# A change to a kernel

A Trainium2 kernel in Tile for eight cores. Each change is traced through the code before it is run; then its result is given, and at the end why.

## The inputs

From the reference program:

~~~python
kernel_name = 'mk_conv_seq_d2_conv_nchw256_57440d'
~~~

The reference program's inputs, by name, type and shape, before any split over the cores:

~~~text
x: bfloat16 [4, 256, 64, 64]
L0_conv_q_weight: bfloat16 [32, 256]
L0_conv_k_weight: bfloat16 [32, 256]
L0_conv_v_weight: bfloat16 [256, 256]
L0_conv_gamma: bfloat16 [1]
L1_conv_wf: bfloat16 [32, 256]
L1_conv_bf: bfloat16 [32]
L1_conv_wg: bfloat16 [32, 256]
L1_conv_bg: bfloat16 [32]
L1_conv_wh: bfloat16 [32, 256]
L1_conv_bh: bfloat16 [32]
L1_conv_wv: bfloat16 [256, 32]
L1_conv_bv: bfloat16 [256]
L1_conv_gamma: bfloat16 [1]
~~~

## The kernel

This version passes the check below.

~~~python
import concourse.bass as bass
import concourse.tile as tile
from concourse import mybir
from concourse.masks import make_identity
from concourse.libnrt import (
    PhysicalAddress,
    get_dma_mask_from_physical,
    logical_to_physical_core_id,
)
F32 = mybir.dt.float32
BF16 = mybir.dt.bfloat16
F16 = mybir.dt.float16
AF = mybir.ActivationFunctionType
OP = mybir.AluOpType
AX = mybir.AxisListType
ET = mybir.EngineType
HALF = 2048
QC = 256
NCH = HALF // QC
MS = 4096.0
PIECE = 512
def input_shard_spec():
    return {"x": (("core_a", "core_b"), None, None, None)}
def kernel(tc, ins, outs):
    nc = tc.nc
    out = outs[0].rearrange("b (t p) h w -> p b t (h w)", p=128)
    x = ins["x"].rearrange("b (t p) h w -> p (b t) (h w)", p=128)
    import contextlib
    with contextlib.ExitStack() as es:
        const = es.enter_context(tc.sbuf_pool(name="const", bufs=1))
        work = es.enter_context(tc.sbuf_pool(name="work", bufs=2))
        ppool = es.enter_context(tc.sbuf_pool(name="pp", bufs=4))
        ps_s = es.enter_context(tc.psum_pool(name="ps_s", bufs=2))
        ps_a = es.enter_context(tc.psum_pool(name="ps_a", bufs=1))
        ps_m = es.enter_context(tc.psum_pool(name="ps_m", bufs=2))
        pid = nc.sync.partition_id()
        half = pid % 2
        xsb = const.tile([128, 2, 2 * HALF], BF16, name="xsb")
        qk_nat = const.tile([64, 256], BF16, name="qk_nat")
        fgh_nat = const.tile([96, 256], BF16, name="fgh_nat")
        wv_nat = const.tile([128, 2, 256], BF16, name="wv_nat")
        wv1_nat = const.tile([128, 2, 32], BF16, name="wv1_nat")
        nc.scalar.dma_start(out=qk_nat[0:32], in_=ins["L0_conv_q_weight"][:, :])
        nc.scalar.dma_start(out=qk_nat[32:64], in_=ins["L0_conv_k_weight"][:, :])
        nc.scalar.dma_start(
            out=wv_nat[:],
            in_=ins["L0_conv_v_weight"][:, :].rearrange("(t p) c -> p t c", p=128),
        )
        for i, w in enumerate(["wf", "wg", "wh"]):
            nc.scalar.dma_start(
                out=fgh_nat[32 * i : 32 * i + 32], in_=ins["L1_conv_" + w][:, :]
            )
        nc.scalar.dma_start(
            out=wv1_nat[:],
            in_=ins["L1_conv_wv"][:, :].rearrange("(t p) c -> p t c", p=128),
        )
        for h, off in ((0, half * HALF), (1, (1 - half) * HALF)):
            for j in range(2):
                nc.sync.dma_start(
                    out=xsb[:, :, h * HALF + j * 1024 : h * HALF + (j + 1) * 1024],
                    in_=x[:, :, bass.ds(off + j * 1024, 1024)],
                )
        gam0 = const.tile([128, 1], BF16, name="gam0")
        gam1 = const.tile([128, 1], BF16, name="gam1")
        nc.gpsimd.dma_start(
            out=gam0[:], in_=ins["L0_conv_gamma"][:].unsqueeze(0).to_broadcast([128, 1])
        )
        nc.gpsimd.dma_start(
            out=gam1[:], in_=ins["L1_conv_gamma"][:].unsqueeze(0).to_broadcast([128, 1])
        )
        bcol = const.tile([128, 4], BF16, name="bcol")
        nc.gpsimd.memset(bcol[:], 0.0)
        nc.gpsimd.dma_start(out=bcol[0:32, 0:1], in_=ins["L1_conv_bf"][:].unsqueeze(1))
        nc.gpsimd.dma_start(out=bcol[64:96, 0:1], in_=ins["L1_conv_bf"][:].unsqueeze(1))
        nc.gpsimd.dma_start(out=bcol[0:32, 1:2], in_=ins["L1_conv_bg"][:].unsqueeze(1))
        nc.gpsimd.dma_start(out=bcol[0:32, 2:3], in_=ins["L1_conv_bh"][:].unsqueeze(1))
        bv_row = const.tile([1, 256], BF16, name="bv_row")
        nc.gpsimd.dma_start(out=bv_row[:], in_=ins["L1_conv_bv"][:].unsqueeze(0))
        identb = const.tile([128, 128], BF16, name="identb")
        identh = const.tile([128, 128], F16, name="identh")
        make_identity(nc, identb[:])
        make_identity(nc, identh[:])
        gam = const.tile([128, 2], F32, name="gam")
        nc.vector.tensor_copy(gam[:, 0:1], gam0[:])
        nc.vector.tensor_copy(gam[:, 1:2], gam1[:])
        bias = const.tile([128, 3], F32, name="bias")
        nc.vector.tensor_copy(bias[:, 0:2], bcol[:, 0:2])
        nc.vector.memset(bias[:, 2:3], 0.0)
        nc.vector.memset(bias[32:33, 1:3], MS)
        nc.vector.memset(bias[96:97, 2:3], MS)
        bh = const.tile([32, 1], BF16, name="bh")
        nc.vector.tensor_copy(bh[:], bcol[0:32, 2:3])
        flag_i = const.tile([1, 1], mybir.dt.int32, name="flag_i")
        ident1 = const.tile([128, 128], F32, name="ident1")
        nc.vector.tensor_copy(ident1[:], identb[:])
        ones = const.tile([128, 1], BF16, name="ones")
        nc.vector.memset(ones[:], 1.0)
        wq = const.tile([128, 2, 128], BF16, name="wq")
        wk = const.tile([128, 2, 192], BF16, name="wk")
        wf = const.tile([128, 2, 128], BF16, name="wf")
        wg = const.tile([128, 2, 128], BF16, name="wg")
        wh = const.tile([128, 2, 32], BF16, name="wh")
        wvT = const.tile([128, 2, 256], BF16, name="wvT")
        wv1 = const.tile([33, 256], F16, name="wv1")
        wv1b = const.tile([32, 256], BF16, name="wv1b")
        qa = const.tile([128, HALF], F16, name="qa")
        ka = const.tile([128, HALF], F16, name="ka")
        sq = const.tile([128, 2, HALF], BF16, name="sq")
        va = const.tile([128, 32, 258], F16, name="va")
        fa = const.tile([128, HALF], F16, name="fa")
        ga = const.tile([128, HALF], F16, name="ga")
        ha = const.tile([128, 32, 34], F16, name="ha")
        y16 = const.tile([128, 2, HALF], F16, name="y16")
        mxall = const.tile([128, 16, 8], F32, name="mxall")
        mx0 = const.tile([128, 16, 8], F32, name="mx0")
        mcol = [const.tile([128, 2, 128], F16, name=f"mcol{i}") for i in range(2)]
        gbuf = const.tile([128, 4, 8, 2, PIECE], BF16, name="gbuf")
        for t in (wq, wk, wf, wg):
            nc.vector.memset(t[:], 0.0)
        nc.gpsimd.memset(va[:, :, 256:257], 1.0)
        for t in mcol:
            nc.gpsimd.memset(t[:], 0.0)
        nc.gpsimd.memset(ga[64:128, :], 0.0)
        nc.gpsimd.memset(ga[96:97, :], MS)
        nc.gpsimd.memset(ha[:, :, 32:34], 1.0)
        def clamp_copy(eng, dst, src):
            eng(dst, src)
        def wt_qk():
            pt = ps_m.tile([128, 2, 64], BF16, name="pt", tag="ms")
            for c in range(2):
                nc.tensor.transpose(
                    pt[:, c, :], qk_nat[:, c * 128 : c * 128 + 128], identb[0:64, 0:64]
                )
            nc.vector.tensor_copy(wq[:, :, 0:32], pt[:, :, 0:32])
            nc.vector.tensor_copy(wq[:, :, 64:96], pt[:, :, 0:32])
            nc.vector.tensor_copy(wk[:, :, 64:96], pt[:, :, 32:64])
        def wt_v():
            pt = ps_m.tile([128, 2, 256], BF16, name="pt", tag="ms")
            for c in range(2):
                for o in range(2):
                    nc.tensor.transpose(
                        pt[:, c, o * 128 : o * 128 + 128],
                        wv_nat[:, o, c * 128 : c * 128 + 128],
                        identb[:],
                    )
            nc.vector.tensor_copy(wvT[:], pt[:])
        def wt_l1():
            pt = ps_m.tile([128, 2, 96], BF16, name="pt", tag="ms")
            for c in range(2):
                nc.tensor.transpose(
                    pt[:, c, :], fgh_nat[:, c * 128 : c * 128 + 128], identb[0:96, 0:96]
                )
            nc.vector.tensor_copy(wf[:, :, 0:32], pt[:, :, 0:32])
            nc.vector.tensor_copy(wf[:, :, 64:96], pt[:, :, 0:32])
            nc.vector.tensor_copy(wg[:, :, 0:32], pt[:, :, 32:64])
            nc.vector.tensor_copy(wh[:], pt[:, :, 64:96])
            pt = ps_m.tile([32, 256], BF16, name="pt", tag="ms")
            for c in range(2):
                nc.tensor.transpose(pt[:, c * 128 : c * 128 + 128], wv1_nat[:, c, :], identb[:])
            nc.vector.tensor_copy(wv1[0:32, :], pt[:])
            nc.vector.tensor_copy(wv1b[:], pt[:])
            pb = ps_m.tile([1, 256], F32, name="pb", tag="ms")
            nc.tensor.matmul(pb[:], bh[:], wv1b[:], start=True, stop=True)
            nc.vector.tensor_tensor(wv1[32:33, :], pb[:], bv_row[:], OP.add)
        def proj_q(j):
            js = slice(j * 512, j * 512 + 512)
            pq = ps_s.tile([128, 512], F32, name="pq", tag="s")
            for c in range(2):
                nc.tensor.matmul(pq[:], wq[:, c, :], xsb[:, c, js], start=(c == 0), stop=(c == 1))
            nc.vector.tensor_copy(qa[:, js], pq[:])
            nc.vector.tensor_tensor(sq[:, 0, js], qa[:, js], qa[:, js], OP.mult)
        def proj_k(j):
            js = slice(j * 512, j * 512 + 512)
            pk = ps_s.tile([128, 512], F32, name="pk", tag="s")
            for h in range(2):
                for c in range(2):
                    nc.tensor.matmul(
                        pk[:],
                        wk[:, c, 64:192] if h == 0 else wk[:, c, 0:128],
                        xsb[:, c, h * HALF + j * 512 : h * HALF + j * 512 + 512],
                        start=(h == 0 and c == 0), stop=(h == 1 and c == 1),
                    )
            nc.scalar.activation(ka[:, js], pk[:], AF.Identity, bias=bias[:, 2:3])
            nc.vector.tensor_tensor(sq[:, 1, js], ka[:, js], ka[:, js], OP.mult)
        vorder = [t for j in range(16) for t in (j, 16 + j)]
        def proj_v(i):
            pv = ps_m.tile([128, 2, 256], F32, name="pv", tag="ms")
            t0, t1 = vorder[2 * i], vorder[2 * i + 1]
            for k, t in enumerate((t0, t1)):
                for c in range(2):
                    nc.tensor.matmul(
                        pv[:, k, :], xsb[:, c, t * 128 : t * 128 + 128], wvT[:, c, :],
                        start=(c == 0), stop=(c == 1),
                    )
            eng = nc.vector.tensor_copy if i % 2 else nc.scalar.copy
            eng(va[:, bass.ds(t0, 2, step=16), 0:256], pv[:])
        def norms1():
            pn = ps_a.tile([128, 2, 16], F32, name="pn", tag="acc0")
            pn2 = ps_a.tile([128, 16], F32, name="pn2", tag="acc1")
            for t in range(16):
                ts = slice(t * 128, t * 128 + 128)
                for dst, a, r in ((pn[:, 0], 0, 0), (pn[:, 1], 1, 0), (pn2[:], 1, 64)):
                    nc.tensor.matmul(
                        dst[:, t : t + 1], sq[r : r + 32, a, ts], ones[r : r + 32, :],
                        start=True, stop=True,
                    )
            nm = work.tile([128, 3], F32, name="nm")
            nc.vector.reduce_max(nm[:, 0:2], pn[:], axis=AX.X)
            nc.vector.reduce_max(nm[:, 2:3], pn2[:], axis=AX.X)
            nc.vector.tensor_tensor(nm[:, 1:2], nm[:, 1:2], nm[:, 2:3], OP.max)
            return nm
        def norms2(nm):
            pr = ps_a.tile([1, 2, 128], F32, name="prn", tag="acc1")
            for k in range(2):
                nc.tensor.transpose(pr[:, k, :], nm[:, k : k + 1], ident1[:])
            n2 = work.tile([1, 2], F32, name="n2")
            nc.vector.reduce_max(n2[:], pr[:], axis=AX.X)
            fl = work.tile([1, 1], F32, name="fl")
            nc.vector.tensor_tensor(fl[:], n2[:, 0:1], n2[:, 1:2], OP.mult)
            nc.vector.tensor_scalar(flag_i[:], fl[:], 3600.0, None, OP.is_gt)
        def max_half(qt, kt, mx, t, jk, r):
            pm = ps_m.tile([128, 512], F32, name="pm", tag="ms")
            nc.tensor.matmul(
                pm[:],
                qt[64 * r : 64 * r + 64, t * 128 : t * 128 + 128],
                kt[64 * r : 64 * r + 64, jk * 512 : jk * 512 + 512],
                start=True, stop=True,
            )
            nc.vector.reduce_max(mx[:, t, 2 * jk + r : 2 * jk + r + 1], pm[:], axis=AX.X)
        def max_rows(qt, mx, c):
            mc = mcol[c % 2]
            mm = work.tile([128, 2], F32, name="mm", tag="mm", bufs=2)
            nc.vector.reduce_max(mm[:], mx[:, 2 * c : 2 * c + 2, :], axis=AX.X)
            nc.vector.tensor_scalar(
                mc[:, :, bass.ds(32, 2, step=64)],
                mm[:].unsqueeze(2).to_broadcast([128, 2, 2]),
                -1.0 / MS, None, OP.mult,
            )
        def max_rows2(qt, c):
            mc = mcol[c % 2]
            pr = ps_m.tile([128, 2, 128], F16, name="pr", tag="ms")
            for t in range(2):
                nc.tensor.transpose(pr[:, t, :], mc[:, t, :], identh[:])
            for r in (32, 96):
                nc.vector.tensor_copy(
                    qt[r : r + 1, c * QC : c * QC + QC],
                    pr[r : r + 1, :, :].rearrange("p a b -> p (a b)"),
                )
        stiles, ptiles, accs = {}, {}, {}
        def S(L, c, j):
            qt, kt = ((qa, ka), (fa, ga))[L]
            s = ps_s.tile([128, 2, 2, QC], F32, name="s", tag="s")
            for jj in range(2):
                for r in range(2):
                    k0 = (2 * j + jj) * 128
                    nc.tensor.matmul(
                        s[:, r, jj, :],
                        kt[64 * r : 64 * r + 64, k0 : k0 + 128],
                        qt[64 * r : 64 * r + 64, c * QC : c * QC + QC],
                        start=True, stop=True,
                    )
            p = ppool.tile([128, 2, 2, QC], BF16, name="p", tag="p")
            nc.scalar.activation(p[:], s[:], AF.Exp)
            ptiles[L, c, j] = p
        def PV(L, c, j):
            vt, nv = ((va, 257), (ha, 33))[L]
            if j == 0 and L == 0:
                accs[L, c] = [
                    ps_a.tile([128, nv], F32, name=f"acc{t}", tag=f"acc{t}") for t in range(2)
                ]
            elif j == 0:
                both = ps_a.tile([128, 2, 64], F32, name="both", tag=f"acc{c % 2}")
                accs[L, c] = [both[:, t, 0:nv] for t in range(2)]
            acc, p = accs[L, c], ptiles.pop((L, c, j))
            for t in range(2):
                for r in range(2):
                    for jj in range(2):
                        nc.tensor.matmul(
                            acc[t][:],
                            p[:, r, jj, t * 128 : t * 128 + 128],
                            vt[:, 16 * r + 2 * j + jj, 0:nv],
                            start=(j == 0 and r == 0 and jj == 0 and (L == 0 or t == 0)),
                            stop=(j == 7 and r == 1 and jj == 1),
                            **({} if L == 0 else dict(skip_group_check=True)),
                        )
        def norm_out(L, c):
            acc = accs.pop((L, c))
            nv = (256, 33)[L]
            os = []
            for t in range(2):
                rc = work.tile([128, 1], F32, name="rc", tag="rc", bufs=4)
                nc.vector.reciprocal(rc[:], acc[t][:, 256 - 224 * L : 257 - 224 * L])
                o = work.tile([128, nv], F16, name=f"o{L}", tag=f"o{L}", bufs=4)
                nc.vector.tensor_scalar(
                    o[:], acc[t][:, 0:nv], rc[:], gam[:, L : L + 1], OP.mult, OP.mult
                )
                os.append(o)
            return os
        def y_part(c, os):
            cs = slice(c * QC, c * QC + QC)
            pT = ps_m.tile([128, 2, QC], F16, name="pT", tag="ms")
            for t in range(2):
                for h in range(2):
                    nc.tensor.transpose(
                        pT[:, h, t * 128 : t * 128 + 128],
                        os[t][:, h * 128 : h * 128 + 128], identh[:],
                    )
            nc.vector.tensor_tensor(y16[:, :, cs], pT[:], xsb[:, :, cs], OP.add)
        def fgh_part(c):
            cs = slice(c * QC, c * QC + QC)
            pf = ps_m.tile([128, 2, QC], F32, name="pf", tag="ms")
            for w, k in ((wf, 0), (wg, 1)):
                for h in range(2):
                    nc.tensor.matmul(
                        pf[:, k, :], w[:, h, :], y16[:, h, cs], start=(h == 0), stop=(h == 1)
                    )
            ph = ps_m.tile([128, 2, 32], F32, name="ph", tag="ms")
            for t in range(2):
                for h in range(2):
                    q0 = c * QC + t * 128
                    nc.tensor.matmul(
                        ph[:, t, :], y16[:, h, q0 : q0 + 128], wh[:, h, :],
                        start=(h == 0), stop=(h == 1),
                    )
            nc.vector.tensor_scalar(ga[0:64, cs], pf[0:64, 1, :], bias[0:64, 1:2], None, OP.add)
            nc.vector.tensor_scalar(fa[:, cs], pf[:, 0, :], bias[:, 0:1], None, OP.add)
            nc.vector.tensor_copy(ha[:, 2 * c : 2 * c + 2, 0:32], ph[:])
        order = es.enter_context(
            tc.manual_schedule(engines={ET.PE, ET.Activation, ET.DVE})
        )
        wt_qk()
        for j in (0, 1):
            proj_q(j)
            proj_k(j)
        wt_v()
        for j in (2, 3):
            proj_q(j)
            proj_k(j)
        for i in range(3):
            proj_v(i)
        nm = norms1()
        for i in range(3, 6):
            proj_v(i)
        norms2(nm)
        for i in range(6, 16):
            proj_v(i)
        wt_l1()
        unsafe = nc.values_load(flag_i[:])
        with tc.If(unsafe > 0):
            for c in range(NCH):
                for t in (2 * c, 2 * c + 1):
                    for jk in range(4):
                        for r in range(2):
                            max_half(qa, ka, mx0, t, jk, r)
                max_rows(qa, mx0, c)
                max_rows2(qa, c)
        with tc.collective(
            replica_groups=[list(range(8))], shared_outs=[ga[:], ha[:], gbuf[:]], sems=8
        ) as cc:
            xs, outsem = cc.sems[0:4], cc.sems[4:8]
            def exchange(i):
                gs = slice(i * 512, i * 512 + 512)
                for arm in tc.SwitchCoreId([ET.Pool], n=128):
                    me = arm.pa
                    to = PhysicalAddress.from_phys(me.phys ^ 1)
                    mask = get_dma_mask_from_physical(me.phys, me.phys ^ 1)
                    kw = dict(
                        remote_sem=xs[i], pid=to.pnc, routing_id=to.rid, dma_engine_mask=mask
                    )
                    cc.remote_dma(ga[64:96, gs], ga[0:32, gs], **kw)
                    cc.remote_dma(
                        ha[:, 16 + 4 * i : 20 + 4 * i, :].rearrange("p a b -> p (a b)"),
                        ha[:, 4 * i : 4 * i + 4, :].rearrange("p a b -> p (a b)"),
                        **kw,
                    )
                cc.wait_inc(xs[i], 32, acquire=[ga[64:96, gs], ha[:, 16 + 4 * i : 20 + 4 * i, :]])
            todo = []
            done = set()
            def more(step, tiles, groups):
                for t in tiles:
                    for g in groups:
                        todo.extend((step, t, g, r) for r in range(2))
            S(0, 0, 0)
            S(0, 0, 1)
            pend = None
            for c in range(NCH):
                for j in range(8):
                    PV(0, c, j)
                    if j + 2 < 8:
                        S(0, c, j + 2)
                    elif c + 1 < NCH:
                        S(0, c + 1, j - 6)
                    if pend is not None:
                        if j == 0:
                            y_part(c - 1, pend)
                        elif j == 1:
                            fgh_part(c - 1)
                            pend = None
                            g = c // 2
                            k = 8 * c + j
                            if c % 2 == 0:
                                exchange(g - 1)
                                more(k + 1, range(2 * c - 2, 2 * c), range(g - 1))
                                more(k + 4, range(2 * c), [g - 1])
                            else:
                                more(k + 1, range(2 * c - 2, 2 * c), range(g))
                    if j != 0 or c == 0:
                        for _ in range(2):
                            if todo and todo[0][0] <= 8 * c + j:
                                u = todo.pop(0)[1:]
                                done.add(u)
                                max_half(fa, ga, mxall, *u)
                pend = norm_out(0, c)
            y_part(NCH - 1, pend)
            fgh_part(NCH - 1)
            exchange(3)
            def left(c):
                return [
                    (t, k, r)
                    for k in range(4) for t in (2 * c, 2 * c + 1) for r in range(2)
                    if (t, k, r) not in done
                ]
            def x0_part(os):
                px = ps_m.tile([33, QC], F16, name="px", tag="ms")
                for t in range(2):
                    nc.tensor.transpose(px[:, t * 128 : t * 128 + 128], os[t][:], identh[:])
                x0 = work.tile([33, QC], F16, name="x0", tag="x0")
                nc.vector.tensor_copy(x0[:], px[:])
                return x0
            ots = {}
            def out_part(c, x0):
                i = c // 2
                if c % 2 == 0:
                    ots[i] = work.tile([128, 2, PIECE], BF16, name="ot", tag="ot", bufs=2)
                ot = ots[i]
                po = ps_m.tile([128, 2, QC], F32, name="po", tag="ms")
                for h in range(2):
                    nc.tensor.matmul(
                        po[:, h, :], wv1[:, h * 128 : h * 128 + 128], x0[:], start=True, stop=True
                    )
                o0 = (c % 2) * QC
                nc.vector.tensor_tensor(
                    ot[:, :, o0 : o0 + QC], po[:], y16[:, :, c * QC : c * QC + QC], OP.add
                )
                if c % 2 == 0:
                    return
                nc.sync.dma_start(out=out[:, 0, :, i * PIECE : i * PIECE + PIECE], in_=ot[:])
                for arm in tc.SwitchCoreId([ET.Pool, ET.SP], n=256):
                    lg, node = arm.logical, arm.node_id_4
                    root = logical_to_physical_core_id(lg - lg % 8, node)
                    if lg % 8 == 0:
                        inc = 0
                        for r in range(1, 8):
                            src = logical_to_physical_core_id(lg + r, node)
                            inc += get_dma_mask_from_physical(src, root).bit_count()
                        cc.wait_inc(outsem[i], inc, acquire=[gbuf[:, i]])
                        for r in range(1, 8):
                            n0 = (r % 2) * HALF + i * PIECE
                            nc.sync.dma_start(
                                out=out[:, r // 2, :, n0 : n0 + PIECE], in_=gbuf[:, i, r]
                            )
                    else:
                        to = PhysicalAddress.from_phys(root)
                        cc.remote_dma(
                            gbuf[:, i, lg % 8].rearrange("p a b -> p (a b)"),
                            ot[:].rearrange("p a b -> p (a b)"),
                            remote_sem=outsem[i],
                            pid=to.pnc, routing_id=to.rid,
                            dma_engine_mask=get_dma_mask_from_physical(arm.pa.phys, root),
                        )
            fill, fill_due = [], {}
            for c in range(NCH):
                fill += [lambda u=u: max_half(fa, ga, mxall, *u) for u in left(c)]
                fill.append(lambda c=c: max_rows(fa, mxall, c))
                fill.append(lambda c=c: max_rows2(fa, c))
                if c == 0:
                    for f in fill:
                        f()
                    fill = []
                else:
                    due = len(fill)
                    fill_due[c] = due
            S(1, 0, 0)
            S(1, 0, 1)
            pend = None
            x0 = None
            ndone = 0
            for c in range(NCH):
                for j in range(8):
                    k = 8 * c + j
                    if j + 2 < 8:
                        S(1, c, j + 2)
                    elif c + 1 < NCH:
                        S(1, c + 1, j - 6)
                    PV(1, c, j)
                    if pend is not None and j == 2:
                        x0 = x0_part(pend)
                    elif pend is not None and j == 4:
                        out_part(c - 1, x0)
                        pend = None
                    want = max(
                        [-(-n * (k + 1) // (8 * cc_ - 3)) for cc_, n in fill_due.items() if cc_ > c],
                        default=0,
                    )
                    while ndone < min(want, len(fill)):
                        fill[ndone]()
                        ndone += 1
                pend = norm_out(1, c)
            out_part(NCH - 1, x0_part(pend))
~~~

## The check

Each version is built for the chip and then run in the instruction-level simulator with its race detector on. The run must end, and the outputs must be finite and agree with the reference within bounds. A version can fail by a data race, a semaphore race, a deadlock, NaN or inf, wrong values, a read of memory that it has not written, or a refusal by the build. The simulator fills memory that was never written with NaN and refuses most reads of bytes that still belong to an earlier tile. Tile gives a tile its slot at its first write; tiles of one tag take their slots in the order in which the code first writes them, while other ready work may be reordered; a deadlock over slots is found when the kernel is built. The race detector takes semaphore waits and drains, with what follows from them, as order. Queue order serves between TensorE's matmuls and transposes, except in the row-tile case below; on another engine it does not order a compute instruction's write after an earlier compute instruction's read, whatever the distance. It also counts as data races, when nothing orders them, two engines on one PSUM bank and 32-partition quadrant, reads included; two matmuls from different row tiles of one tiling mode into one bank and quadrant; and two Pool instructions in which different Q7 cores both read or both write the same 16 partitions, the cores being counted from each operand's start partition. A wait on an engine's compute instruction covers its earlier compute instructions. Most reads of SBUF or PSUM bytes last written under another tensor's name are refused, padding included.

## Change 1, to the kernel above

~~~diff
--- before.py
+++ after.py
@@ -31,8 +31,13 @@
         work = es.enter_context(tc.sbuf_pool(name="work", bufs=2))
         ppool = es.enter_context(tc.sbuf_pool(name="pp", bufs=4))
         ps_s = es.enter_context(tc.psum_pool(name="ps_s", bufs=2))
-        ps_a = es.enter_context(tc.psum_pool(name="ps_a", bufs=1))
-        ps_m = es.enter_context(tc.psum_pool(name="ps_m", bufs=2))
+        ps_b = es.enter_context(tc.psum_pool(name="ps_b", bufs=1))
+        scratch = {"tags": [0, 1, 2, 3], "n": 0}
+        def bank(shape, dt, name, tag=None):
+            if tag is None:
+                tag = scratch["tags"][scratch["n"] % len(scratch["tags"])]
+                scratch["n"] += 1
+            return ps_b.tile(shape, dt, name=name, tag=f"b{tag}")
         pid = nc.sync.partition_id()
         half = pid % 2
         xsb = const.tile([128, 2, 2 * HALF], BF16, name="xsb")
@@ -126,7 +131,7 @@
         def clamp_copy(eng, dst, src):
             eng(dst, src)
         def wt_qk():
-            pt = ps_m.tile([128, 2, 64], BF16, name="pt", tag="ms")
+            pt = bank([128, 2, 64], BF16, "pt")
             for c in range(2):
                 nc.tensor.transpose(
                     pt[:, c, :], qk_nat[:, c * 128 : c * 128 + 128], identb[0:64, 0:64]
@@ -135,7 +140,7 @@
             nc.vector.tensor_copy(wq[:, :, 64:96], pt[:, :, 0:32])
             nc.vector.tensor_copy(wk[:, :, 64:96], pt[:, :, 32:64])
         def wt_v():
-            pt = ps_m.tile([128, 2, 256], BF16, name="pt", tag="ms")
+            pt = bank([128, 2, 256], BF16, "pt")
             for c in range(2):
                 for o in range(2):
                     nc.tensor.transpose(
@@ -145,7 +150,7 @@
                     )
             nc.vector.tensor_copy(wvT[:], pt[:])
         def wt_l1():
-            pt = ps_m.tile([128, 2, 96], BF16, name="pt", tag="ms")
+            pt = bank([128, 2, 96], BF16, "pt")
             for c in range(2):
                 nc.tensor.transpose(
                     pt[:, c, :], fgh_nat[:, c * 128 : c * 128 + 128], identb[0:96, 0:96]
@@ -154,12 +159,12 @@
             nc.vector.tensor_copy(wf[:, :, 64:96], pt[:, :, 0:32])
             nc.vector.tensor_copy(wg[:, :, 0:32], pt[:, :, 32:64])
             nc.vector.tensor_copy(wh[:], pt[:, :, 64:96])
-            pt = ps_m.tile([32, 256], BF16, name="pt", tag="ms")
+            pt = bank([32, 256], BF16, "pt")
             for c in range(2):
                 nc.tensor.transpose(pt[:, c * 128 : c * 128 + 128], wv1_nat[:, c, :], identb[:])
             nc.vector.tensor_copy(wv1[0:32, :], pt[:])
             nc.vector.tensor_copy(wv1b[:], pt[:])
-            pb = ps_m.tile([1, 256], F32, name="pb", tag="ms")
+            pb = bank([1, 256], F32, "pb")
             nc.tensor.matmul(pb[:], bh[:], wv1b[:], start=True, stop=True)
             nc.vector.tensor_tensor(wv1[32:33, :], pb[:], bv_row[:], OP.add)
         def proj_q(j):
@@ -184,7 +189,7 @@
             nc.vector.tensor_tensor(sq[:, 1, js], ka[:, js], ka[:, js], OP.mult)
         vorder = [t for j in range(16) for t in (j, 16 + j)]
         def proj_v(i):
-            pv = ps_m.tile([128, 2, 256], F32, name="pv", tag="ms")
+            pv = bank([128, 2, 256], F32, "pv")
             t0, t1 = vorder[2 * i], vorder[2 * i + 1]
             for k, t in enumerate((t0, t1)):
                 for c in range(2):
@@ -195,8 +200,8 @@
             eng = nc.vector.tensor_copy if i % 2 else nc.scalar.copy
             eng(va[:, bass.ds(t0, 2, step=16), 0:256], pv[:])
         def norms1():
-            pn = ps_a.tile([128, 2, 16], F32, name="pn", tag="acc0")
-            pn2 = ps_a.tile([128, 16], F32, name="pn2", tag="acc1")
+            pn = bank([128, 2, 16], F32, "pn")
+            pn2 = bank([128, 16], F32, "pn2")
             for t in range(16):
                 ts = slice(t * 128, t * 128 + 128)
                 for dst, a, r in ((pn[:, 0], 0, 0), (pn[:, 1], 1, 0), (pn2[:], 1, 64)):
@@ -210,7 +215,7 @@
             nc.vector.tensor_tensor(nm[:, 1:2], nm[:, 1:2], nm[:, 2:3], OP.max)
             return nm
         def norms2(nm):
-            pr = ps_a.tile([1, 2, 128], F32, name="prn", tag="acc1")
+            pr = bank([1, 2, 128], F32, "prn")
             for k in range(2):
                 nc.tensor.transpose(pr[:, k, :], nm[:, k : k + 1], ident1[:])
             n2 = work.tile([1, 2], F32, name="n2")
@@ -219,7 +224,7 @@
             nc.vector.tensor_tensor(fl[:], n2[:, 0:1], n2[:, 1:2], OP.mult)
             nc.vector.tensor_scalar(flag_i[:], fl[:], 3600.0, None, OP.is_gt)
         def max_half(qt, kt, mx, t, jk, r):
-            pm = ps_m.tile([128, 512], F32, name="pm", tag="ms")
+            pm = bank([128, 512], F32, "pm")
             nc.tensor.matmul(
                 pm[:],
                 qt[64 * r : 64 * r + 64, t * 128 : t * 128 + 128],
@@ -236,9 +241,9 @@
                 mm[:].unsqueeze(2).to_broadcast([128, 2, 2]),
                 -1.0 / MS, None, OP.mult,
             )
-        def max_rows2(qt, c):
+        def max_rows2(qt, c, tag=None):
             mc = mcol[c % 2]
-            pr = ps_m.tile([128, 2, 128], F16, name="pr", tag="ms")
+            pr = bank([128, 2, 128], F16, "pr", tag)
             for t in range(2):
                 nc.tensor.transpose(pr[:, t, :], mc[:, t, :], identh[:])
             for r in (32, 96):
@@ -266,10 +271,10 @@
             vt, nv = ((va, 257), (ha, 33))[L]
             if j == 0 and L == 0:
                 accs[L, c] = [
-                    ps_a.tile([128, nv], F32, name=f"acc{t}", tag=f"acc{t}") for t in range(2)
+                    bank([128, nv], F32, f"acc{t}", 2 * (c % 2) + t) for t in range(2)
                 ]
             elif j == 0:
-                both = ps_a.tile([128, 2, 64], F32, name="both", tag=f"acc{c % 2}")
+                both = bank([128, 2, 64], F32, "both", c % 2)
                 accs[L, c] = [both[:, t, 0:nv] for t in range(2)]
             acc, p = accs[L, c], ptiles.pop((L, c, j))
             for t in range(2):
@@ -298,7 +303,7 @@
             return os
         def y_part(c, os):
             cs = slice(c * QC, c * QC + QC)
-            pT = ps_m.tile([128, 2, QC], F16, name="pT", tag="ms")
+            pT = bank([128, 2, QC], F16, "pT")
             for t in range(2):
                 for h in range(2):
                     nc.tensor.transpose(
@@ -308,13 +313,13 @@
             nc.vector.tensor_tensor(y16[:, :, cs], pT[:], xsb[:, :, cs], OP.add)
         def fgh_part(c):
             cs = slice(c * QC, c * QC + QC)
-            pf = ps_m.tile([128, 2, QC], F32, name="pf", tag="ms")
+            pf = bank([128, 2, QC], F32, "pf")
             for w, k in ((wf, 0), (wg, 1)):
                 for h in range(2):
                     nc.tensor.matmul(
                         pf[:, k, :], w[:, h, :], y16[:, h, cs], start=(h == 0), stop=(h == 1)
                     )
-            ph = ps_m.tile([128, 2, 32], F32, name="ph", tag="ms")
+            ph = bank([128, 2, 32], F32, "ph")
             for t in range(2):
                 for h in range(2):
                     q0 = c * QC + t * 128
@@ -384,6 +389,7 @@
             S(0, 0, 1)
             pend = None
             for c in range(NCH):
+                scratch["tags"] = [2 - 2 * (c % 2), 3 - 2 * (c % 2)]
                 for j in range(8):
                     PV(0, c, j)
                     if j + 2 < 8:
@@ -391,9 +397,9 @@
                     elif c + 1 < NCH:
                         S(0, c + 1, j - 6)
                     if pend is not None:
-                        if j == 0:
+                        if j == 1:
                             y_part(c - 1, pend)
-                        elif j == 1:
+                        elif j == 2:
                             fgh_part(c - 1)
                             pend = None
                             g = c // 2
@@ -404,7 +410,7 @@
                                 more(k + 4, range(2 * c), [g - 1])
                             else:
                                 more(k + 1, range(2 * c - 2, 2 * c), range(g))
-                    if j != 0 or c == 0:
+                    if j != 0 and j != 1:
                         for _ in range(2):
                             if todo and todo[0][0] <= 8 * c + j:
                                 u = todo.pop(0)[1:]
@@ -420,20 +426,20 @@
                     for k in range(4) for t in (2 * c, 2 * c + 1) for r in range(2)
                     if (t, k, r) not in done
                 ]
-            def x0_part(os):
-                px = ps_m.tile([33, QC], F16, name="px", tag="ms")
+            def x0_part(os, tag):
+                px = bank([33, QC], F16, "px", tag)
                 for t in range(2):
                     nc.tensor.transpose(px[:, t * 128 : t * 128 + 128], os[t][:], identh[:])
                 x0 = work.tile([33, QC], F16, name="x0", tag="x0")
                 nc.vector.tensor_copy(x0[:], px[:])
                 return x0
             ots = {}
-            def out_part(c, x0):
+            def out_part(c, x0, tag):
                 i = c // 2
                 if c % 2 == 0:
                     ots[i] = work.tile([128, 2, PIECE], BF16, name="ot", tag="ot", bufs=2)
                 ot = ots[i]
-                po = ps_m.tile([128, 2, QC], F32, name="po", tag="ms")
+                po = bank([128, 2, QC], F32, "po", tag)
                 for h in range(2):
                     nc.tensor.matmul(
                         po[:, h, :], wv1[:, h * 128 : h * 128 + 128], x0[:], start=True, stop=True
@@ -468,11 +474,16 @@
                             pid=to.pnc, routing_id=to.rid,
                             dma_engine_mask=get_dma_mask_from_physical(arm.pa.phys, root),
                         )
+            scratch["tags"] = [2, 3]
             fill, fill_due = [], {}
             for c in range(NCH):
-                fill += [lambda u=u: max_half(fa, ga, mxall, *u) for u in left(c)]
+                us = left(c)
+                fill += [
+                    lambda p=us[i : i + 2]: [max_half(fa, ga, mxall, *u) for u in p]
+                    for i in range(0, len(us), 2)
+                ]
                 fill.append(lambda c=c: max_rows(fa, mxall, c))
-                fill.append(lambda c=c: max_rows2(fa, c))
+                fill.append(lambda c=c: max_rows2(fa, c, c % 2))
                 if c == 0:
                     for f in fill:
                         f()
@@ -494,9 +505,9 @@
                         S(1, c + 1, j - 6)
                     PV(1, c, j)
                     if pend is not None and j == 2:
-                        x0 = x0_part(pend)
+                        x0 = x0_part(pend, (c + 1) % 2)
                     elif pend is not None and j == 4:
-                        out_part(c - 1, x0)
+                        out_part(c - 1, x0, (c + 1) % 2)
                         pend = None
                     want = max(
                         [-(-n * (k + 1) // (8 * cc_ - 3)) for cc_, n in fill_due.items() if cc_ > c],
@@ -506,4 +517,4 @@
                         fill[ndone]()
                         ndone += 1
                 pend = norm_out(1, c)
-            out_part(NCH - 1, x0_part(pend))
+            out_part(NCH - 1, x0_part(pend, 0), 0)
~~~

### Trace

1. The diff, hunk by hunk.
- Pools: `ps_a` (tags acc0, acc1) and `ps_m` (2 slots of "ms") become `ps_b`, bufs=1, tags b0..b3. `bank()` rotates over `scratch["tags"]` unless a tag is given.
- wt_qk, wt_v, wt_l1, proj_v, norms1, norms2, max_half: scratch by rotation.
- max_rows2: optional pinned tag.
- PV: layer 0 accumulators go to b(2*(c%2)+t); layer 1 `both` goes to b(c%2).
- y_part, fgh_part: rotation.
- Layer 0 loop: scratch is the pair that chunk c does not accumulate in; y_part moves to j=1, fgh_part and exchange to j=2; max_half units run at j=2..7.
- x0_part, out_part: pinned tag argument.
- Layer 1: scratch [2, 3]; max_half fills are emitted in pairs; `max_rows2(fa, c, c % 2)`; x0_part and out_part on `(c + 1) % 2`; the tail uses tag 0.

2. Space. `s` is 2*2*256*4 = 4096 B, two banks, in two slots: 4 banks. b0..b3 are one bank each (the largest tile is 512 fp32 = 2048 B). The total is 8 banks, which is what PSUM has.

3. Prologue. Do pn and pn2 share a bank, given their row tiles 0 and 64? n runs: wt_qk 0, wt_v 1, proj_v 2, 3, 4, pn 5, pn2 6, so b1 and b2. Next are proj_v 7, 8, 9, `prn` 10 (b2, after the reduce of pn2 earlier on DVE), proj_v 11..20, and wt_l1 21, 22, 23. Each reuse follows an already emitted reader. In the If, 17 tiles per c rotate over four tags, each read before its tag returns. Closed.

4. Layer 0. c=0 accumulates in b0, b1; c=1 in b2, b3 with scratch b0, b1. Does y_part(0) at c=1, j=1 meet a live accumulator? `pend = norm_out(0, c)` was emitted at the end of c=0, so the DVE reads of acc0 and acc1 precede it. pT, pf, ph take x, y, x of the pair; ph waits for the y16 add, which is earlier in DVE order. At the next chunk's j=0 the accumulators take the scratch pair, whose last pm was reduced at j=7. The last chunk, c=7, accumulates in b2, b3, and norm_out(0, 7) precedes the layer 1 scratch [2, 3]. No cycle appears.

5. Row tiles: max_half with r=0 and r=1 alternate between the two scratch tags, and reuse of a tag waits for the reduce_max. Different banks, so no TensorE collision. Moving exchange to j=2 keeps it after fgh_part(c-1), which writes the bytes sent; the r=1 units of that group are queued at `k + 4`, after the exchange's wait.

6. Layer 1 has pinned tags, so the emission time of max_rows2 matters: its tag c'%2 equals that of `both` for chunk c'-2. Is it ever emitted inside chunk c'-2? That needs `done`, hence the layer 0 queue:
- c=2, k=18: 8 units at step 22 (tiles 0..3, g0); j=6, 7 take 4.
- c=3, k=26: 4 units at 27 (tiles 4, 5, g0); j=2..5 take 8. Empty.
- c=4, k=34: 4 at 35 (tiles 6, 7, g0), 16 at 38 (tiles 0..7, g1); j=3, 4 take 4, j=6, 7 take 4. 12 remain.
- c=5, k=42: 8 at 43 (tiles 8, 9, g0 and g1); 12 taken, 8 remain.
- c=6, k=50: 8 at 51 (tiles 10, 11), 24 at 54 (tiles 0..11, g2); 12 taken: tiles 8, 9 and tile 10.
- c=7, k=58: 12 more appended at 59; 12 taken: tile 11 (4), then g2 for tiles 0..3 (8).

7. Hence left(c): c=0 and c=1 keep g3 only, 4 units; c=2..5 keep g2 and g3, 8 units; c=6, 7 keep all 16. With pairs plus max_rows and max_rows2, fill entries are 4 for c=1, 6 each for c=2..5, 10 each for c=6, 7. fill for c=0 runs at once and is reset. fill_due: 1:4, 2:10, 3:16, 4:22, 5:28, 6:38, 7:48.

8. `want` takes the maximum over every later chunk of n*(k+1)/(8*cc_-3). Rates: 4/5=0.80, 10/13=0.77, 16/21=0.76, 22/29=0.76, 28/37=0.76, 38/45=0.84, 48/53=0.906. The last chunk therefore drives the pace: want = ceil(48(k+1)/53). The last entry for each c' is its max_rows2:
- c'=1, entry 4: k+1=4, chunk 0, tag 1; `both`(0) is b0. Fine.
- c'=2, entry 10: k+1 > 9.94, k=9, chunk 1, j=1, tag 0; `both`(0) was read by norm_out(1, 0). Fine.
- c'=3, entry 16: k+1 > 16.56, k=16, chunk 2, j=0, tag 1; `both`(1) was read by norm_out(1, 1) just before. Fine.
- c'=4, entry 22: k+1 > 21*53/48 = 23.19, k+1=24, k=23, which is chunk 2, j=7. At that tick 48*24/53 = 21.74, ceiling 22. The tag is 4%2 = 0, and chunk 2's `both` is in b0.

9. Is `both`(2) still needed at that point? The fill loop stands inside the j loop, after `PV(1, c, j)`; `pend = norm_out(1, c)` follows the j loop. So b0 still has readers to come: the reciprocal and tensor_scalar on DVE. `bufs=1` gives b0 a single slot, and `pr` needs it at its first transpose. `manual_schedule` covers PE, Activation and DVE; in code order DVE has the two copies from `pr` before norm_out's reads. The copies wait for the transposes, the transposes wait for the slot, and the slot waits for norm_out's reads, which stand behind the copies. The cycle closes.

10. Could another order open it? The tiles of b0 are first written in code order, and PE and DVE are held to the written order, so nothing lets norm_out pass the copies. The cycle does not depend on data or core.

11. Remaining places. x0_part and out_part at chunk c use the tag of `both`(c-1), already read: x0_part at j=2, out_part at j=4 after px was copied. The tail uses tag 0; `both`(7) is b1 and `both`(6) is read. Lambda defaults bind `p` and `c` at creation. Operand kinds are unchanged.

12. Weighing: no race or bad read was found, and one slot cycle is certain at layer 1, chunk 2, j=7, met when the schedule is built. The forecast is a deadlock over b0.

Verdict before the run: it deadlocks (chance of passing: 4 in 100).

### Result

The version deadlocked.

~~~text
concourse.bass_interp.DeadlockException: Deadlock detected!
Tile pr_4306 (needed by I-4307, InstMatmult from kernel.py::248) is waiting for a slot of tag 'b0' of pool 'ps_b' (bufs=1); all of that tag's slots are held by both_3669.
If the tiles on a line above must be live at the same time, raise bufs= for their tag or give some of them another tag.
Core 0, ins I-4308, InstMatmult from kernel.py::248 deadlocked waiting for instruction I-4307, InstMatmult from kernel.py::248 to start in instruction I-4308
Core 0, ins I-4309, InstTensorCopy from kernel.py::250 deadlocked waiting for instruction I-4307, InstMatmult from kernel.py::248 to complete in instruction I-4309
Core 0, ins I-4309, InstTensorCopy from kernel.py::250 deadlocked waiting for instruction I-4308, InstMatmult from kernel.py::248 to complete in instruction I-4309
Core 0, ins I-4310, InstTensorCopy from kernel.py::250 deadlocked waiting for instruction I-4309, InstTensorCopy from kernel.py::250 to start in instruction I-4310
Core 0, ins I-4312, InstReciprocal from kernel.py::297 deadlocked waiting for instruction I-4310, InstTensorCopy from kernel.py::250 to start in instruction I-4312
Core 0, ins I-4314, InstTensorScalarPtr from kernel.py::299 deadlocked waiting for instruction I-4312, InstReciprocal from kernel.py::297 to complete in instruction I-4314
Core 0, ins I-4316, InstReciprocal from kernel.py::297 deadlocked waiting for instruction I-4312, InstReciprocal from kernel.py::297 to start in instruction I-4316
Core 0, ins I-4316, InstReciprocal from kernel.py::297 deadlocked waitin
~~~

## Trying a fix

Steps 8 and 9 found it: `pr_4306` is chunk 4's `pr`, `both_3669` is `both`(2) in `b0`. I-4307 is the first transpose; I-4309 and I-4310 are its copies; I-4312 is norm_out's reciprocal behind them. The message is cut at the second I-4316 line.

~~~diff
--- before.py
+++ after.py
@@ -476,4 +476,5 @@
                         )
             scratch["tags"] = [2, 3]
+            scratch["free"] = 0
             fill, fill_due = [], {}
             for c in range(NCH):
@@ -484,5 +485,5 @@
                 ]
                 fill.append(lambda c=c: max_rows(fa, mxall, c))
-                fill.append(lambda c=c: max_rows2(fa, c, c % 2))
+                fill.append(lambda c=c: max_rows2(fa, c, scratch["free"]))
                 if c == 0:
                     for f in fill:
@@ -498,4 +499,5 @@
             ndone = 0
             for c in range(NCH):
+                scratch["free"] = (c + 1) % 2
                 for j in range(8):
                     k = 8 * c + j
~~~

The lambda reads `scratch["free"]` when it runs, so `pr` takes the bank that the running chunk's `both` does not hold. `norm_out(1, c - 1)` has read that bank, and `px`, `po` and `pr` there are each read before the next is emitted. The pace of the fill stays, every `max_rows2` still precedes its `S`, and PSUM stays at 8 banks. The remaining risk is a race that the deadlock hid, which steps 3 to 5 make unlikely. Chance of passing: 90 in 100.

The patched version passed the check.

The run confirms that `scratch["free"]`, read when the lambda runs, clears the refusal and that no race, wrong value or second slot cycle showed behind it; the patched version was not run on a chip. The patch cures the fault for the check. It gives up no part of the change: max_rows2 stays on b0 and b1, max_half on b2 and b3. The printed code shows no other place to mend.

## Why change 1 failed

The deciding rule is one slot per tag, with first writes in code order: a tile takes its slot only after the reads of the tile that held it, and under `tc.manual_schedule` those reads must not stand behind an instruction that needs the new tile. It comes from the stated check, `bufs=1` and the message. Before the change `pr` came from `ps_m` and the accumulators from `ps_a`, so neither could wait for the other's slot.

On a chip. The build stops while the instructions are being ordered, so no program exists and nothing reaches a chip.

The trace in hindsight. The forecast was right. One detail is false without effect: step 4 says that the scratch pair's last pm was reduced at j=7, but by step 6 chunk 3 takes its last unit at j=5 and chunks 0 and 1 take none; there the last readers come earlier still and no cycle follows. Steps 6 to 9 decided it and hold, and their counts recount: at k+1 = 23 the value is 20.83, so `want` is 21; at 24 it reaches 22.

The trace stopped at that entry. Recounted, entry 28 (chunk 5, tag 1) would fall at k = 29, inside chunk 3 with `both` in b1. That is the same clash, not run by itself, and the patched version's `scratch["free"]` removes it too. The last two, entries 38 and 48, fall at k = 40 and k = 51, in chunks 5 and 6, where the tag and the bank of `both` differ.

To carry over. When single-slot tags are shared between a live accumulator and deferred work, compute the tick at which each deferred call actually runs, and compare its tag with the accumulator live then; a parity taken from the deferred item's own index proves nothing by itself.
